# Message stage: shorter period for the tiles gathered on TensorE, an earlier conversion of the edge keys, and an earlier build of the scaled split table

A Trainium2 kernel in raw Bass, reviewed for correctness before it was run.

## The reference

~~~python
import numpy as np
import jax
import jax.numpy as jnp
def _softmax(x, axis=-1):
    return jax.nn.softmax(x, axis=axis)
def _gelu(x):
    return jax.nn.gelu(x, approximate=True)
def _silu(x):
    return jax.nn.silu(x)
def _sigmoid(x):
    return jax.nn.sigmoid(x)
def _layernorm(x, axis=-1, eps=1e-05):
    m = jnp.mean(x, axis=axis, keepdims=True)
    v = jnp.var(x, axis=axis, keepdims=True)
    return (x - m) / jnp.sqrt(v + eps)
def _scatter_add(tgt, idx, src, axis=0):
    return tgt.at[idx].add(src)
def _segment_sum(src, seg, n):
    return jax.ops.segment_sum(src, seg, n)
kernel_name = 'mk_gnn_preln_d4_gnn_r32_286106'
def setup_inputs(seed: int=0):
    np.random.seed(seed)
    _w = jnp.asarray
    def _rec_inputs():
        import jax
        import jax.numpy as jnp
        _gk = jax.random.key(seed)
        x = -0.000202 + 1 * jax.random.normal(jax.random.fold_in(_gk, 1), (3125, 64), jnp.float32)
        _s = jax.random.randint(jax.random.fold_in(_gk, 2), (50000,), 0, 3125, jnp.int32)
        _d = jax.random.randint(jax.random.fold_in(_gk, 3), (50000,), 0, 3125, jnp.int32)
        _loop = jnp.arange(3125, dtype=jnp.int32)
        src = jnp.concatenate([_s, _d, _loop])
        dst = jnp.concatenate([_d, _s, _loop])
        _o = jnp.argsort(dst, stable=True)
        src = src[_o]
        dst = dst[_o]
        edge_attr_32 = 0.000283511 + 1.00007 * jax.random.normal(jax.random.fold_in(_gk, 12), (103125, 32), jnp.float32)
        edge_attr_64 = -2.25437e-05 + 0.999858 * jax.random.normal(jax.random.fold_in(_gk, 13), (103125, 64), jnp.float32)
        edge_weight = jax.random.uniform(jax.random.fold_in(_gk, 15), (103125,), jnp.float32, 0.0, 0.999999)
        return (x, src, dst, edge_attr_32, edge_attr_64, edge_weight)
    x, src, dst, edge_attr_32, edge_attr_64, edge_weight = _rec_inputs()
    def _L0_gnn_setup():
        import jax, jax.numpy as jnp
        import numpy as np
        N_NODES = 3125
        N_EDGES = 50000
        D = 64
        K = 10
        ALPHA = 0.1
        key = jax.random.key(seed)
        kx, kw, kb, ks, kd = jax.random.split(key, 5)
        x = jax.random.normal(kx, (N_NODES, D), dtype=jnp.float32)
        lim = 1.0 / np.sqrt(D)
        W = jax.random.uniform(kw, (D, D), minval=-lim, maxval=lim, dtype=jnp.float32)
        b = jax.random.uniform(kb, (D,), minval=-lim, maxval=lim, dtype=jnp.float32)
        src = jax.random.randint(ks, (N_EDGES,), 0, N_NODES, dtype=jnp.int32)
        dst = jax.random.randint(kd, (N_EDGES,), 0, N_NODES, dtype=jnp.int32)
        return {'x': x, 'W': W, 'b': b, 'src': src, 'dst': dst}
    _L0_gnn_all = _L0_gnn_setup()
    _L0_gnn_in = {k: v for k, v in _L0_gnn_all.items() if k in ('W', 'b')}
    del _L0_gnn_all
    def _L1_gnn_setup():
        import jax, jax.numpy as jnp
        import numpy as np
        N_NODES = 3125
        N_EDGES = 50000
        D = 64
        def _gcn_norm(edge_index, edge_weight, n):
            src = jnp.concatenate([edge_index[0], jnp.arange(n, dtype=edge_index.dtype)])
            dst = jnp.concatenate([edge_index[1], jnp.arange(n, dtype=edge_index.dtype)])
            w = jnp.concatenate([edge_weight, jnp.ones((n,), edge_weight.dtype)])
            deg = jax.ops.segment_sum(w, dst, num_segments=n)
            dinv = jnp.where(deg > 0, jax.lax.rsqrt(deg), 0.0)
            norm = dinv[src] * w * dinv[dst]
            return (src, dst, norm)
        def _gcn_conv(x, W, b, src, dst, norm, n):
            h = x @ W
            msg = h[src] * norm[:, None]
            out = jax.ops.segment_sum(msg, dst, num_segments=n)
            return out + b
        key = jax.random.key(seed)
        ks = jax.random.split(key, 9)
        x = jax.random.normal(ks[0], (N_NODES, D), dtype=jnp.float32)
        edge_index = jax.random.randint(ks[1], (2, N_EDGES), 0, N_NODES, dtype=jnp.int64)
        edge_attr = jax.random.uniform(ks[2], (N_EDGES,), dtype=jnp.float32)
        def glorot(k, din, dout):
            s = np.sqrt(6.0 / (din + dout)).astype(np.float32)
            return jax.random.uniform(k, (din, dout), jnp.float32, -s, s)
        return {'x': x, 'edge_index': edge_index, 'edge_attr': edge_attr, 'W1': glorot(ks[3], D, D), 'b1': jnp.zeros((D,), jnp.float32), 'W2': glorot(ks[4], D, D), 'b2': jnp.zeros((D,), jnp.float32), 'W3': glorot(ks[5], D, D), 'b3': jnp.zeros((D,), jnp.float32)}
    _L1_gnn_all = _L1_gnn_setup()
    _L1_gnn_in = {k: v for k, v in _L1_gnn_all.items() if k in ('W1', 'b1', 'W2', 'b2', 'W3', 'b3')}
    del _L1_gnn_all
    def _L2_gnn_setup():
        import math
        import jax, jax.numpy as jnp
        import numpy as np
        N_NODES = 50000
        N_EDGES = 18750
        IN_CH = 64
        HEADS = 2
        C = 64
        HC = HEADS * C
        EDGE_DIM = 32
        def _layernorm(x, g, b, eps=1e-05):
            m = jnp.mean(x, axis=-1, keepdims=True)
            v = jnp.mean(jnp.square(x - m), axis=-1, keepdims=True)
            return (x - m) / jnp.sqrt(v + eps) * g + b
        key = jax.random.key(seed)
        ks = jax.random.split(key, 12)
        s = 0.05
        return {'x': jax.random.normal(ks[0], (N_NODES, IN_CH), jnp.float32), 'edge_index': jax.random.randint(ks[1], (2, N_EDGES), 0, N_NODES, dtype=jnp.int64), 'edge_attr': jax.random.normal(ks[2], (N_EDGES, EDGE_DIM), jnp.float32), 'Wq': s * jax.random.normal(ks[3], (IN_CH, HC), jnp.float32), 'bq': jnp.zeros((HC,), jnp.float32), 'Wk': s * jax.random.normal(ks[4], (IN_CH, HC), jnp.float32), 'bk': jnp.zeros((HC,), jnp.float32), 'Wv': s * jax.random.normal(ks[5], (IN_CH, HC), jnp.float32), 'bv': jnp.zeros((HC,), jnp.float32), 'We': s * jax.random.normal(ks[6], (EDGE_DIM, HC), jnp.float32), 'Wp': s * jax.random.normal(ks[7], (HC, IN_CH), jnp.float32), 'bp': jnp.zeros((IN_CH,), jnp.float32), 'ln1_g': jnp.ones((IN_CH,), jnp.float32), 'ln1_b': jnp.zeros((IN_CH,), jnp.float32), 'ln2_g': jnp.ones((IN_CH,), jnp.float32), 'ln2_b': jnp.zeros((IN_CH,), jnp.float32), 'W1': s * jax.random.normal(ks[8], (IN_CH, IN_CH), jnp.float32), 'b1': jnp.zeros((IN_CH,), jnp.float32), 'W2': s * jax.random.normal(ks[9], (IN_CH, IN_CH), jnp.float32), 'b2': jnp.zeros((IN_CH,), jnp.float32)}
    _L2_gnn_all = _L2_gnn_setup()
    _L2_gnn_in = {k: v for k, v in _L2_gnn_all.items() if k in ('Wq', 'bq', 'Wk', 'bk', 'Wv', 'bv', 'We', 'Wp', 'bp', 'ln1_g', 'ln1_b', 'ln2_g', 'ln2_b', 'W1', 'b1', 'W2', 'b2')}
    del _L2_gnn_all
    def _L3_gnn_setup():
        import jax, jax.numpy as jnp
        import numpy as np
        N_NODES = 3125
        N_EDGES = 31250
        D_H = 64
        D_E = 64
        D_M = 64
        D_O = 64
        key = jax.random.key(seed)
        ks = jax.random.split(key, 8)
        hid = jax.random.normal(ks[0], (N_NODES, D_H), dtype=jnp.float32)
        edge_feat = jax.random.normal(ks[1], (N_EDGES, D_E), dtype=jnp.float32)
        src = jax.random.randint(ks[2], (N_EDGES,), 0, N_NODES)
        dst = jax.random.randint(ks[3], (N_EDGES,), 0, N_NODES)
        W1 = jax.random.normal(ks[4], (D_E + D_H, D_M), dtype=jnp.float32) * (1.0 / np.sqrt(D_E + D_H))
        b1 = jnp.zeros((D_M,), dtype=jnp.float32)
        W2 = jax.random.normal(ks[5], (D_M + D_H, D_O), dtype=jnp.float32) * (1.0 / np.sqrt(D_M + D_H))
        b2 = jnp.zeros((D_O,), dtype=jnp.float32)
        return {'hid': hid, 'edge_feat': edge_feat, 'src': src, 'dst': dst, 'W1': W1, 'b1': b1, 'W2': W2, 'b2': b2}
    _L3_gnn_all = _L3_gnn_setup()
    _L3_gnn_in = {k: v for k, v in _L3_gnn_all.items() if k in ('W1', 'b1', 'W2', 'b2')}
    del _L3_gnn_all
    return {'x': x, 'src': src, 'dst': dst, 'edge_attr_32': edge_attr_32, 'edge_attr_64': edge_attr_64, 'edge_weight': edge_weight, 'L0_gnn_W': _L0_gnn_in['W'], 'L0_gnn_b': _L0_gnn_in['b'], 'L1_gnn_W1': _L1_gnn_in['W1'], 'L1_gnn_b1': _L1_gnn_in['b1'], 'L1_gnn_W2': _L1_gnn_in['W2'], 'L1_gnn_b2': _L1_gnn_in['b2'], 'L1_gnn_W3': _L1_gnn_in['W3'], 'L1_gnn_b3': _L1_gnn_in['b3'], 'L2_gnn_Wq': _L2_gnn_in['Wq'], 'L2_gnn_bq': _L2_gnn_in['bq'], 'L2_gnn_Wk': _L2_gnn_in['Wk'], 'L2_gnn_bk': _L2_gnn_in['bk'], 'L2_gnn_Wv': _L2_gnn_in['Wv'], 'L2_gnn_bv': _L2_gnn_in['bv'], 'L2_gnn_We': _L2_gnn_in['We'], 'L2_gnn_Wp': _L2_gnn_in['Wp'], 'L2_gnn_bp': _L2_gnn_in['bp'], 'L2_gnn_ln1_g': _L2_gnn_in['ln1_g'], 'L2_gnn_ln1_b': _L2_gnn_in['ln1_b'], 'L2_gnn_ln2_g': _L2_gnn_in['ln2_g'], 'L2_gnn_ln2_b': _L2_gnn_in['ln2_b'], 'L2_gnn_W1': _L2_gnn_in['W1'], 'L2_gnn_b1': _L2_gnn_in['b1'], 'L2_gnn_W2': _L2_gnn_in['W2'], 'L2_gnn_b2': _L2_gnn_in['b2'], 'L3_gnn_W1': _L3_gnn_in['W1'], 'L3_gnn_b1': _L3_gnn_in['b1'], 'L3_gnn_W2': _L3_gnn_in['W2'], 'L3_gnn_b2': _L3_gnn_in['b2']}
def reference(x, src, dst, edge_attr_32, edge_attr_64, edge_weight, L0_gnn_W, L0_gnn_b, L1_gnn_W1, L1_gnn_b1, L1_gnn_W2, L1_gnn_b2, L1_gnn_W3, L1_gnn_b3, L2_gnn_Wq, L2_gnn_bq, L2_gnn_Wk, L2_gnn_bk, L2_gnn_Wv, L2_gnn_bv, L2_gnn_We, L2_gnn_Wp, L2_gnn_bp, L2_gnn_ln1_g, L2_gnn_ln1_b, L2_gnn_ln2_g, L2_gnn_ln2_b, L2_gnn_W1, L2_gnn_b1, L2_gnn_W2, L2_gnn_b2, L3_gnn_W1, L3_gnn_b1, L3_gnn_W2, L3_gnn_b2):
    import jax
    import jax.numpy as jnp
    def _L0_gnn_ref(x, W, b, src, dst):
        import jax, jax.numpy as jnp
        import numpy as np
        N_NODES = 3125
        N_EDGES = 50000
        D = 64
        K = 10
        ALPHA = 0.1
        h0 = x @ W + b
        ones = jnp.ones((src.shape[0],), dtype=x.dtype)
        deg_out = jax.ops.segment_sum(ones, src, num_segments=N_NODES)
        deg_in = jax.ops.segment_sum(ones, dst, num_segments=N_NODES)
        norm_src = jnp.where(deg_out > 0, jax.lax.rsqrt(jnp.maximum(deg_out, 1.0)), 0.0)[:, None]
        norm_dst = jnp.where(deg_in > 0, jax.lax.rsqrt(jnp.maximum(deg_in, 1.0)), 0.0)[:, None]
        h = h0
        for _ in range(K):
            msg = (h * norm_src)[src]
            agg = jax.ops.segment_sum(msg, dst, num_segments=N_NODES)
            h = (1.0 - ALPHA) * (agg * norm_dst) + ALPHA * h0
        return h
    def _L1_gnn_ref(x, edge_index, edge_attr, W1, b1, W2, b2, W3, b3):
        import jax, jax.numpy as jnp
        import numpy as np
        N_NODES = 3125
        N_EDGES = 50000
        D = 64
        def _gcn_norm(edge_index, edge_weight, n):
            src = jnp.concatenate([edge_index[0], jnp.arange(n, dtype=edge_index.dtype)])
            dst = jnp.concatenate([edge_index[1], jnp.arange(n, dtype=edge_index.dtype)])
            w = jnp.concatenate([edge_weight, jnp.ones((n,), edge_weight.dtype)])
            deg = jax.ops.segment_sum(w, dst, num_segments=n)
            dinv = jnp.where(deg > 0, jax.lax.rsqrt(deg), 0.0)
            norm = dinv[src] * w * dinv[dst]
            return (src, dst, norm)
        def _gcn_conv(x, W, b, src, dst, norm, n):
            h = x @ W
            msg = h[src] * norm[:, None]
            out = jax.ops.segment_sum(msg, dst, num_segments=n)
            return out + b
        n = x.shape[0]
        src, dst, norm = _gcn_norm(edge_index, edge_attr, n)
        h = jax.nn.relu(_gcn_conv(x, W1, b1, src, dst, norm, n))
        h = jax.nn.relu(_gcn_conv(h, W2, b2, src, dst, norm, n))
        return _gcn_conv(h, W3, b3, src, dst, norm, n)
    def _L2_gnn_ref(x, edge_index, edge_attr, Wq, bq, Wk, bk, Wv, bv, We, Wp, bp, ln1_g, ln1_b, ln2_g, ln2_b, W1, b1, W2, b2):
        import math
        import jax, jax.numpy as jnp
        import numpy as np
        N_NODES = 50000
        N_EDGES = 18750
        IN_CH = 64
        HEADS = 2
        C = 64
        HC = HEADS * C
        EDGE_DIM = 32
        def _layernorm(x, g, b, eps=1e-05):
            m = jnp.mean(x, axis=-1, keepdims=True)
            v = jnp.mean(jnp.square(x - m), axis=-1, keepdims=True)
            return (x - m) / jnp.sqrt(v + eps) * g + b
        n = x.shape[0]
        residual = x
        h = _layernorm(x, ln1_g, ln1_b)
        q = (h @ Wq + bq).reshape(n, HEADS, C)
        k = (h @ Wk + bk).reshape(n, HEADS, C)
        v = (h @ Wv + bv).reshape(n, HEADS, C)
        src, tgt = (edge_index[0], edge_index[1])
        e = (edge_attr @ We).reshape(-1, HEADS, C)
        qi = q[tgt]
        kj = k[src] + e
        vj = v[src] + e
        alpha = jnp.sum(qi * kj, axis=-1) / math.sqrt(C)
        amax = jax.ops.segment_max(alpha, tgt, num_segments=n)
        ex = jnp.exp(alpha - amax[tgt])
        den = jax.ops.segment_sum(ex, tgt, num_segments=n)
        a = ex / (den[tgt] + 1e-08)
        agg = jax.ops.segment_sum(a[:, :, None] * vj, tgt, num_segments=n)
        out = agg.reshape(n, HC) @ Wp + bp
        out = out + residual
        res2 = out
        o = _layernorm(out, ln2_g, ln2_b)
        o = jax.nn.gelu(o @ W1 + b1, approximate=False) @ W2 + b2
        return o + res2
    def _L3_gnn_ref(hid, edge_feat, src, dst, W1, b1, W2, b2):
        import jax, jax.numpy as jnp
        import numpy as np
        N_NODES = 3125
        N_EDGES = 31250
        D_H = 64
        D_E = 64
        D_M = 64
        D_O = 64
        edge_in = jnp.concatenate([edge_feat, hid[src]], axis=1)
        msg = jax.nn.relu(edge_in @ W1 + b1)
        msg_sum = jax.ops.segment_sum(msg, dst, num_segments=N_NODES)
        cnt = jax.ops.segment_sum(jnp.ones((msg.shape[0],), dtype=msg.dtype), dst, num_segments=N_NODES)
        reduced = msg_sum / jnp.maximum(cnt, 1.0)[:, None]
        node_in = jnp.concatenate([reduced, hid], axis=1)
        return jax.nn.relu(node_in @ W2 + b2)
    edge_index = jnp.stack([src, dst])
    h = jnp.maximum(_layernorm(x, axis=-1), 0.0)
    x = x + _L0_gnn_ref(h, L0_gnn_W, L0_gnn_b, src, dst)
    h = jnp.maximum(_layernorm(x, axis=-1), 0.0)
    x = x + _L1_gnn_ref(h, edge_index, edge_weight, L1_gnn_W1, L1_gnn_b1, L1_gnn_W2, L1_gnn_b2, L1_gnn_W3, L1_gnn_b3)
    h = jnp.maximum(_layernorm(x, axis=-1), 0.0)
    x = x + _L2_gnn_ref(h, edge_index, edge_attr_32, L2_gnn_Wq, L2_gnn_bq, L2_gnn_Wk, L2_gnn_bk, L2_gnn_Wv, L2_gnn_bv, L2_gnn_We, L2_gnn_Wp, L2_gnn_bp, L2_gnn_ln1_g, L2_gnn_ln1_b, L2_gnn_ln2_g, L2_gnn_ln2_b, L2_gnn_W1, L2_gnn_b1, L2_gnn_W2, L2_gnn_b2)
    h = jnp.maximum(_layernorm(x, axis=-1), 0.0)
    x = x + _L3_gnn_ref(h, edge_attr_64, src, dst, L3_gnn_W1, L3_gnn_b1, L3_gnn_W2, L3_gnn_b2)
    return x
_drawn_inputs = setup_inputs
def setup_inputs(seed=0):
    import zlib
    import numpy as np
    out = dict(_drawn_inputs(seed))
    spreads = {'L1_gnn_b1': (0.0, 0.1),
     'L1_gnn_b2': (0.0, 0.1),
     'L1_gnn_b3': (0.0, 0.1),
     'L2_gnn_bq': (0.0, 0.8),
     'L2_gnn_bk': (0.0, 2.0),
     'L2_gnn_bv': (0.0, 0.341),
     'L2_gnn_bp': (0.0, 0.1),
     'L2_gnn_ln1_g': (1.0, 0.6),
     'L2_gnn_ln1_b': (0.0, 0.8),
     'L2_gnn_ln2_g': (1.0, 0.6),
     'L2_gnn_ln2_b': (0.0, 2.0),
     'L2_gnn_b1': (0.0, 0.662),
     'L2_gnn_b2': (0.0, 0.1),
     'L3_gnn_b1': (0.0, 0.639),
     'L3_gnn_b2': (0.0, 0.29)}
    factors = {'edge_attr_32': 3.4,
     'edge_weight': 7.327,
     'L2_gnn_Wq': 7.382,
     'L2_gnn_Wk': 8.0,
     'L2_gnn_We': 3.3,
     'edge_attr_64': 3.729}
    for name, (base, spread) in spreads.items():
        noise = np.random.default_rng([zlib.crc32(name.encode()), seed]).standard_normal(out[name].shape)
        drawn = base * np.exp(spread * noise) if base else spread * noise
        out[name] = jnp.asarray(drawn.astype(out[name].dtype))
    for name, factor in factors.items():
        out[name] = (out[name] * factor).astype(out[name].dtype)
    return out
~~~

## The kernel before

This version passed the check below.

Parts that the change does not touch are left out, as marked.

~~~python
from contextlib import ExitStack
import numpy as np
import concourse.bass as bass
from concourse import mybir
F32 = mybir.dt.float32
F16 = mybir.dt.float16
BF16 = mybir.dt.bfloat16
I32 = mybir.dt.int32
I16 = mybir.dt.int16
ALU = mybir.AluOpType
ACT = mybir.ActivationFunctionType
X = mybir.AxisListType.X
XY = mybir.AxisListType.XY
P = 128
NODES = 3125
EDGES = 103125
D = 64
NCH = 25
NPAD = NCH * P
HOPS = 10
ALPHA = 0.1
EPS = 1e-5
TE = 256
T1 = -(-EDGES // TE)
EPAD = T1 * TE
BW = 16
J1 = -(-NODES // BW)
NDST = J1 * BW
BCOL = NCH * BW
TB = 128
T0 = EPAD // TB
BB = 8
# ... lines 33 to 35 left out
TP = 10
NBATCH = -(-V0 // TP)
GV = 5
VT = NBATCH * TP
LEG = 2 * TP
NLEG = VT // LEG
WALK = LEG + LEG // GV
WALK_AT = 6160
BOUNDED = "the table is written from values that are clamped when it is made"
CW = NCH * BB
CAW = CW + NCH + 1
BANKS = 8
ROW, COL, CHUNK, WHI, WLO = range(5)
VISW = 640
BD = 64
J2 = NDST // BD
JN = 2 * NCH
JPAD = 64
V2 = T1 + J2 - 1
V2P = 460
DC = 512
GROUP = DC // P
WDOWN = 2.0 ** -10
NDC = -(-NDST // DC)
ENDS = 32
PLACES = {"block": (64, 0), "slot": (96, VISW // 4)}
WALK_ROWS = (0, 32, 64)
R = 8
RT = 64
ROW_HOLDS = VISW // 2
LEG2 = 8
FAR = 1 << 20
# ... lines 68 to 81 left out
class Mem:
    def __init__(self, nc, ctx):
        sb = lambda name, shape, dt: ctx.enter_context(nc.sbuf_tensor(name, shape, dt))
# ... lines 85 to 96 left out
        self.PS = ctx.enter_context(nc.psum_tensor("banks", [P, 8, 512], F32))
        self.PB = [self.PS[:, i, :] for i in range(8)]
        sem = lambda n: ctx.enter_context(nc.semaphore(n))
# ... lines 100 to 133 left out
def stage_tables(nc, m, last0, last, dst, src, edges):
# ... lines 135 to 137 left out
    with ExitStack() as ctx:
        sem = lambda n: ctx.enter_context(nc.semaphore(n))
# ... lines 140 to 147 left out
        for C, K, T, shift, chunk, banks, tbank in ((C0, K1, T0, 3, 320, 0, 0), (C1, K2, T1, 6, 256, 4, 7)):
            VP = K * P
            schemes.append(dict(
                C=C, VP=VP, K=K, T=T, shift=shift, chunk=chunk, banks=banks, tbank=tbank, lastI=take(C).bitcast(I32), blkI=take(C).bitcast(I32),
# ... lines 152 to 336 left out
def stage_build(nc, m, aw):
    with ExitStack() as ctx:
        sem = lambda n: ctx.enter_context(nc.semaphore(n))
# ... lines 340 to 462 left out
LO = 2048.0
HSCALE = 16.0
BLOCKS = P // BW
NPAIRS = HOPS // 2
SUMMED = 5 * BLOCKS
# ... lines 468 to 470 left out
SUMMED_LAST = J1 - SUMMED * (NPAIRS - 1)
NG = -(-NCH // GROUP)
SUMMING = 5
DEGREES_AT = (4, 6, 9, 11, 13)
# ... lines 475 to 491 left out
class Linear:
    def __init__(self, nc, ctx, name, m, bufs, cin, cout, banks=(0, 1, 2, 3), more=(), after=None):
        if after:
            self.turned, self.copied, self.done, self.taken, self.base = after.turned, after.copied, after.done, after.taken, after.base + NG
        else:
            sem = lambda n: ctx.enter_context(nc.semaphore(f"{name}_{n}"))
# ... lines 498 to 539 left out
def stage_layer0_start(nc, m, x, wt, bias):
    with ExitStack() as ctx:
        sem = lambda n: ctx.enter_context(nc.semaphore(n))
# ... lines 543 to 654 left out
def stage_layer0_hops(nc, m, x, aw, halves):
    with ExitStack() as ctx:
        sem = lambda n: ctx.enter_context(nc.semaphore(n))
# ... lines 658 to 686 left out
        deg_taken = sem("hop_deg_taken")
        summed_in = lambda pair: SUMMED_LAST if isinstance(pair, int) and pair == NPAIRS - 1 else SUMMED
        block = ctx.enter_context(nc.Block())
        @block.tensor
        def _(pe):
# ... lines 692 to 701 left out
            def degrees(pair, q, first=False):
                pe.wait_ge(reduced, pair * SUMMED + min(BLOCKS * (q + 1), summed_in(pair)))
                if q == 0 and not first:
                    pe.wait_ge(deg_taken, pair)
                pe.matmul(m.PB[5][:, q:q + 1], part[q % 2], one, start=True, stop=True).then_inc(deg_done, 1)
            def hop(t, k, pair, first=False):
                for c in range(NDC):
                    for a in range(NCH):
                        if c == 0 and a % GROUP == 0 and not first:
                            pe.wait_ge(mixed, NDC * (t - 1) + a // GROUP + 1)
                        ins = pe.matmul(m.PB[c % 4][:, 0:width(c)], z[k][:, a, :, :], counts[:, a, c * DC:c * DC + width(c)],
# ... lines 713 to 716 left out
                    at = NDC * k + c
                    if at == 0 and pair:
                        degrees(pair - 1, 4)
                    if at in DEGREES_AT[0:4] or at in DEGREES_AT and pair == NPAIRS - 1:
                        degrees(pair, DEGREES_AT.index(at), pair == 0)
                back(t, NDC - 1)
            pe.wait_ge(s_one, 1)
# ... lines 724 to 731 left out
        def _(act):
            def high(pair, i):
                act.wait_ge(w_landed[i % 4], pair * (16 * SUMMED // 4) + 16 * (i // 4 + 1))
                if i % 2 == 0 and (not isinstance(pair, int) or pair or i >= 4):
                    act.wait_ge(stored[i // 2 % 2], pair * (16 * SUMMED // 4) + 16 * (i // 4))
                to = split[i // 2 % 2][:, 0, :, i % 2 * BW:(i % 2 + 1) * BW]
# ... lines 738 to 783 left out
        def _(dve):
            def reduce(pair, i):
                q, r = divmod(i, BLOCKS)
                fixed = isinstance(pair, int)
                dve.wait_ge(w_landed[i % 4], pair * (16 * SUMMED // 4) + 16 * (i // 4 + 1))
                if r == 0 and (q >= 2 or not fixed or pair):
                    dve.wait_ge(deg_done, pair * 5 + (q - 1 if q else 0))
                dve.tensor_reduce(part[q % 2][:, r * BW:(r + 1) * BW], ring[i % 4].rearrange("p (a w) -> p w a", a=NCH),
# ... lines 792 to 840 left out
def stage_layer1(nc, m, halves, wts, biases, g1, b1, keep, at_in, we, wq, wk, wv, wp, bq, bk, bv):
    with ExitStack() as ctx:
        sem = lambda n: ctx.enter_context(nc.semaphore(n))
        BP = 2 * BW
# ... lines 845 to 850 left out
        STREAM = NDC - 2
        ORDER = (0, 1, STREAM, 2, NDC - 1, 3, 4)
# ... lines 853 to 872 left out
        def _(sp):
# ... lines 874 to 882 left out
            for n in range(2, 3 * STREAM):
                l, c = divmod(n - 2, STREAM)
                sp.wait_ge(prod_done, l * NDC + ORDER.index(c) + 1)
                load(n // STREAM, n % STREAM)
        @block.tensor
        def _(pe):
            def product(l, c):
                u = l * NDC + ORDER.index(c)
                n = width(c)
                pe.wait_ge(m.w_landed[buffer(l, c)], filled(l, c))
# ... lines 893 to 895 left out
                for a in range(NCH):
                    if c == ORDER[0] and a % GROUP == 0:
                        pe.wait_ge(s_z, l * NG + a // GROUP + 1)
                    for s in range(2):
                        pe.matmul(out, z[l % 2][:, a, :, :], st[buffer(l, c)][:, 0:n // BP, s, a * BP:(a + 1) * BP],
                                  start=(a == 0 and s == 0), stop=False)
                for i in range(-(-n // P)):
                    k = min(P, n - i * P)
# ... lines 904 to 906 left out
            def back(l, c):
                u = l * NDC + ORDER.index(c)
                pe.wait_ge(copied, u + 1)
                if u >= 2:
# ... lines 911 to 916 left out
            for l in range(3):
                for i, c in enumerate(ORDER):
                    product(l, c)
                    if l == 0 and i == 0:
                        pe.wait_ge(s_in, 176)
                    if i:
# ... lines 923 to 964 left out
        def _(dve):
# ... lines 966 to 991 left out
            for u in range(3 * NDC):
# ... lines 993 to 1006 left out
                else:
# ... lines 1008 to 1015 left out
                    chain(dve.tensor_tensor(zc, zc, along(b_norm, g), ALU.add))
                if l < 2 and c == ORDER[-1]:
                    dve.wait_ge(mixed, u + 1)
                    dve.tensor_reduce(gm, maxima, op=ALU.max, axis=X).then_inc(m.max_in, 1)
                    halve(l + 1)
HEADS = 2
WEIGHTS_IN = 15 * 16
HC = HEADS * D
DE = 32
XW = D + DE + 1
ONE = D + DE
MW = D + 1
BIG = 1e30
LOW = 1e20
# ... lines 1030 to 1055 left out
CENTER = NODES // 2
AG = 16
AHOT = 8
TURN_AHEAD = 2
MASK_AHEAD = 4
P_BEHIND = 3
SUM_BEHIND = 5
PICK_AHEAD = 4
KEPT_LOADS, STREAM_LOADS = 16 * (J1 // 4 + 1), 16 * (J1 // 4 + 8)
def picked(t):
    return t >= AG and t % AG >= AG - 2 and t - t % AG + AG <= T1
FETCHED = [t for t in range(T1) if not picked(t)]
PICKS = [t for t in range(0, T1, AG) if picked(t + AG - 2)]
# ... lines 1069 to 1079 left out
def stage_attend_tables(nc, m, keep, s_in, x_out, q_out, w_in, w1, w2, w3, bp, bb2, b3, g2, b2, b1, x_t, q_t):
    with ExitStack() as ctx:
        sem = lambda n: ctx.enter_context(nc.semaphore(n))
# ... lines 1083 to 1209 left out
def stage_attend(nc, m, keep, x_out, q_out, ea, ea_t, src, x_t, q_t):
    with ExitStack() as ctx:
        sem = lambda n: ctx.enter_context(nc.semaphore(n))
# ... lines 1213 to 1219 left out
        XF = take(RT * TE).rearrange("p (t e) -> p t e", t=RT)
# ... lines 1221 to 1225 left out
        PT = [home(TE) for home in (take,) * 2 + (more,) * 2]
# ... lines 1227 to 1256 left out
        def _(sp):
            own = Walk(nc, m, "block", mybir.EngineType.SP)
            for v in range(V2):
                if v < T1:
# ... lines 1261 to 1267 left out
                    if v + PICK_AHEAD in PICKS:
                        q = PICKS.index(v + PICK_AHEAD)
                        wait(sp, key_ready, q)
                        edges = src[(v + PICK_AHEAD + AG - 2) * TE:(v + PICK_AHEAD + AG) * TE]
# ... lines 1272 to 1288 left out
        def _(pe):
            pe.wait_ge(init, 1)
            own = Walk(nc, m, "slot", mybir.EngineType.PE)
            for i in range(-TURN_AHEAD, V2 + SUM_BEHIND):
                t, u = i + TURN_AHEAD, i - P_BEHIND
                if u < V2:
                    wait(pe, copied, t - 1)
                if t < T1 and picked(t):
                    q = PICKS.index(t - t % AG)
                    e = (t % AG - (AG - 2)) * TE
                    pe.wait_ge(m.landed_e[t % R], landed(t))
# ... lines 1300 to 1338 left out
                if 0 <= v < V2:
                    slot = own.of(v)
                    pe.wait_ge(copied, step_of_weights(v))
                    if t < T1 and picked(t):
                        pe.wait_ge(copied, step_of_tile(t))
                    wait(pe, acc_ready, v - 1)
# ... lines 1345 to 1349 left out
        def _(act):
            for i in range(-TURN_AHEAD, V2 + P_BEHIND):
# ... lines 1352 to 1371 left out
                if i + PICK_AHEAD + 3 in PICKS:
                    q = PICKS.index(i + PICK_AHEAD + 3)
                    act.wait_ge(key_landed, STREAM_LOADS + 16 * (q + 1))
                    act.wait_ge(init, 2)
                    wait(act, hot_ready, NCH * q)
                    nc.scalar.activation(key, keyI, ACT.Identity, bias=down).then_inc(key_ready, 1)
                if i - (AG - 2 - PICK_AHEAD) in PICKS:
                    t = i - (AG - 2 - PICK_AHEAD)
                    q = PICKS.index(t)
                    act.wait_ge(hot_used, NCH * (q + 1))
                    if q:
# ... lines 1383 to 1449 left out
def stage_nodes(nc, m, keep, g_t):
    with ExitStack() as ctx:
        sem = lambda n: ctx.enter_context(nc.semaphore(n))
# ... lines 1453 to 1472 left out
        NQ = -(-JN // 4)
# ... lines 1474 to 1493 left out
        def _(pe):
# ... lines 1495 to 1512 left out
            for i in range(-1, NG + 4):
# ... lines 1514 to 1526 left out
                if 0 <= i - 1 < NG:
# ... lines 1528 to 1531 left out
                    pe.matmul(psW[0:rows, 0:n], w_1[0:rows, 0:rows], tT[g % 2][0:rows, 0:n], start=True, stop=True).then_inc(w1_done, 1)
                if i + 1 < NG and 2 * (i + 1) + 1 < NQ:
                    turn_sums(2 * (i + 1) + 1)
                if 0 <= i - 3 < NG:
# ... lines 1536 to 1543 left out
                if i + 1 < NG:
# ... lines 1545 to 1547 left out
                    for q in quads(g):
                        pe.wait_ge(a_copied, q + 1)
                        for k in range(len(quad(q))):
                            at = (q % 2) * P + (k // 2) * D
                            to = sums(g)[(k % 2) * BD:(k % 2 + 1) * BD, at:at + D]
                            for hd in range(HEADS):
                                ins = pe.matmul(to, aT[q % 2][0:XW, k * P + hd * BD:k * P + (hd + 1) * BD], w_out[:, hd * D:(hd + 1) * D],
                                                start=(q == 2 * g and k < 2 and hd == 0), stop=(hd == 1), skip_group_check=True)
                        ins.then_inc(a_done, 1)
        @block.scalar
        def _(act):
# ... lines 1559 to 1562 left out
                n = len(quad(q)) * P
                nc.scalar.copy(aT[q % 2][0:XW, 0:n], psA[0:XW, 0:n]).then_inc(a_copied, 1)
            for i in range(-1, NG + 4):
                if 0 <= i - 3 < NG:
                    g = i - 3
                    n, rows = len(twos(g)) * P, min(len(chunks(g)), 2) * D
                    act.wait_ge(x_turned, g + 1)
                    wait(act, w3_done, g - 1)
                    nc.scalar.activation(xT[g % 2][0:rows, 0:n], psX[0:rows, 0:n], ACT.Relu).then_inc(x_copied, 1)
                if 0 <= i - 1 < NG:
                    g = i - 1
                    n, rows = len(twos(g)) * P, min(len(chunks(g)), 2) * D
                    act.wait_ge(t_turned, g + 1)
                    wait(act, w1_done, g)
                    nc.scalar.copy(tT[g % 2][0:rows, 0:n], psT[0:rows, 0:n]).then_inc(t_copied, 1)
                if i + 1 < NG:
                    turned(2 * (i + 1))
                if 0 <= i - 1 < NG:
                    g = i - 1
                    n, rows = len(twos(g)) * P, min(len(chunks(g)), 2) * D
                    act.wait_ge(w1_done, g + 2)
                    wait(act, w2_done, g - 1)
                    nc.scalar.activation(uT[g % 2][0:rows, 0:n], psW[0:rows, 0:n], ACT.Gelu, bias=b1_c[0:rows, :]).then_inc(gelu_done, 1)
                if i + 1 < NG and 2 * (i + 1) + 1 < NQ:
                    turned(2 * (i + 1) + 1)
                for g, (_, var) in ((i, stats[0]), (i - 2, stats[1])):
                    if 0 <= g < NG:
                        stds += 1
                        act.wait_ge(var_ready, stds)
                        v = of_group(var, g)
                        nc.scalar.sqrt(v, v).then_inc(std_ready, 1)
        @block.vector
        def _(dve):
            chain = m.dve_step.on(dve)
            def weigh(g):
                part = acc[:, 2 * GROUP * g:2 * GROUP * g + 2 * len(chunks(g)), :]
                r = rden[:, 2 * GROUP * g:2 * GROUP * g + 2 * len(chunks(g))]
                dve.tensor_tensor(part, part, spread(r, XW), ALU.mult).then_inc(den, 1)
            def center(g, out, x, stat):
                mean, var = (of_group(v, g) for v in stat)
                chain(dve.tensor_reduce(mean, x, op=ALU.add, axis=X))
                chain(dve.tensor_scalar(mean, mean, 1.0 / D, None, ALU.mult))
                chain(dve.tensor_tensor(out, x, spread(mean, D), ALU.subtract))
                chain(dve.tensor_tensor(of_group(u, g), out, out, ALU.mult))
                chain(dve.tensor_reduce(var, of_group(u, g), op=ALU.add, axis=X))
                dve.tensor_scalar(var, var, 1.0 / D, EPS, ALU.mult, ALU.add).then_inc(var_ready, 1)
            def norm(g, out, stat, std, ready):
                var = of_group(stat[1], g)
                dve.wait_ge(std_ready, std)
                chain(dve.reciprocal(var, var))
                dve.tensor_tensor(out, out, spread(var, D), ALU.mult).then_inc(ready, 1)
            chain(dve.tensor_scalar(rden, acc[:, :, ONE], 1e-8, None, ALU.add))
            chain(dve.reciprocal(rden, rden))
            weigh(0)
            weigh(1)
            dve.wait_ge(w1_done, 1)
            dve.tensor_tensor(b1_c, b1_c, psW[:, 0:1], ALU.add)
            chain(dve.tensor_scalar(w_1, w_1, g2_c, None, ALU.mult))
            for i in range(NG + 4):
                if i < NG:
                    g = i
                    dve.wait_ge(a_done, min(NQ, 2 * g + 2))
                    chain(dve.tensor_tensor(of_group(u, g), wide(sums(g), g), of_group(h, g), ALU.add))
                    center(g, of_group(t, g), of_group(u, g), stats[0])
                if 0 <= i - 2 < NG:
                    g = i - 2
                    dve.wait_ge(w2_done, g + 1)
                    chain(dve.tensor_tensor(of_group(xs, g), wide(sums(g), g), of_group(xs, g), ALU.add))
                    center(g, of_group(h, g), of_group(xs, g), stats[1])
                if i + 2 < NG:
                    weigh(i + 2)
                if i < NG:
                    norm(i, of_group(t, i), stats[0], first_var(i), t_ready)
                if 0 <= i - 2 < NG:
                    norm(i - 2, of_group(h, i - 2), stats[1], second_var(i - 2), x_ready)
                if 0 <= i - 3 < NG:
                    g = i - 3
                    dve.wait_ge(w3_done, g + 1)
                    dve.tensor_tensor(of_group(gt, g), wide(psG, g), along(b3_s, len(chunks(g))), ALU.add).then_inc(g_ready, 1)
GP = 7
HOT = 32
def on_pe(t):
    return t >= GP and t % GP >= GP - 2 and t - t % GP + GP <= T1
def pool_tiles(t):
    return sum(not on_pe(u) for u in range(t))
def chains():
    return [t for t in range(0, T1, GP) if on_pe(t + GP - 2)]
def chunks_of_step(i):
    return [(q, a) for q, t in enumerate(chains()) for u in range(GP) if i == t - 5 + u for a in range(u * NCH // GP, (u + 1) * NCH // GP)]
def stage_messages(nc, m, keep, w1, w_out, b_out, o_in, ef_t, src, g_t):
    with ExitStack() as ctx:
        sem = lambda n: ctx.enter_context(nc.semaphore(n))
        take = Take(m.big)
        halves = lambda a: a.rearrange("p (s c) -> p s c", s=2)
        acc = keep["acc3"]
        take.at = keep["end"]
        gt = take(NCH * D)
        w_e = take(P)
        w_s = take(P)
        G = [halves(take(2 * D)) for _ in range(R)]
        ef = [take(P) for _ in range(R)]
        M = take(RT * 2 * MW).rearrange("p (t s c) -> p t s c", t=RT, s=2)
        oh = [halves(take(2 * BD)) for _ in range(4)]
        away = [halves(take(2 * BD)) for _ in range(2)]
        T = [halves(take(2 * D)) for _ in range(4)]
        table = take(NCH * D).bitcast(F16).rearrange("p (a s d) -> p a s d", a=NCH, s=2)
        comb = take(D // 2).bitcast(F16)
        hot = [take(TE).bitcast(F16) for _ in range(HOT)]
        keyI = [take(2 * TE).bitcast(I32) for _ in range(2)]
        key = [take(TE).bitcast(F16) for _ in range(2)]
        hT = [take(TE).bitcast(F16) for _ in range(2)]
        down, downI = take(1), m.colsN[:, 7, 0:1].bitcast(I32)
        gmax, gtop, one_row = take(1), take(1, 1), take(P, 1)
        wexp = take(1).bitcast(I32)
        psM = [halves(m.PB[0][:, 0:2 * D]), halves(m.PB[1][:, 0:2 * D])]
        psA = [m.PB[2 + i][0:BD, 0:MW] for i in range(4)]
        psH = [m.PB[6], m.PB[7]]
        init = sem("ms_init"); s_in = sem("ms_in")
        added = sem("ms_added")
        m_done = sem("ms_M")
        m_ready = sem("ms_Ms")
        oh_ready = sem("ms_oh")
        away_ready = sem("ms_away")
        summed = sem("ms_A")
        acc_ready = sem("ms_acc")
        key_ready, hot_ready, hot_used, h_copied = m.key_ready, m.hot_ready, m.hot_used, m.h_copied
        Q0, N0 = len(PICKS), NCH * len(PICKS)
        s_max = sem("ms_max")
        block = ctx.enter_context(nc.Block())
        @block.sync
        def _(sp):
            sp.wait_ge(init, 1)
            for h in range(2):
                sp.dma_start(w_e[h * D:(h + 1) * D, h * D:(h + 1) * D], w1).then_inc(s_in, 16)
            for t in range(T1):
                if t == GP:
                    sp.dma_start(keep["w_o"][0:D, :], w_out[D:HC, :]).then_inc(o_in, 16)
                    sp.dma_start(keep["w_o"][D:P, :], w_out[0:D, :]).then_inc(o_in, 16)
                    sp.dma_start(keep["b_o"], b_out.partition_broadcast(P)).then_inc(o_in, 16)
                wait(sp, m_done, t - R + 1)
                sp.dma_start(ef[t % R], ef_t[t:t + 1, :, :].rearrange("t p e -> p (t e)")).then_inc(m.landed_e[t % R], 16)
                if t % GP == 0 and on_pe(t + 2 * GP - 2):
                    q = chains().index(t + GP)
                    wait(sp, key_ready, Q0 + q - 1)
                    edges = src[(t + 2 * GP - 2) * TE:(t + 2 * GP) * TE]
                    sp.dma_start(keyI[q % 2], edges.partition_broadcast(P)).then_inc(m.landed_q[q % 2], 16)
        @block.gpsimd
        def _(po):
            n = 0
            for t in range(T1):
                if on_pe(t):
                    continue
                wait(po, added, n - R + 1)
                for s in range(2):
                    po.indirect_dma_start(G[n % R][:, s, :], None, g_t.rearrange("a p c -> (a p) c"), bass.IndirectOffsetOnAxis(
                        ap=m.src2[:, s, t:t + 1], axis=0)).then_inc(m.landed_g[n % R], 16)
                n += 1
        @block.tensor
        def _(pe):
            pe.wait_ge(init, 1)
            pe.wait_ge(s_in, 32)
            own = Walk(nc, m, "slot", mybir.EngineType.PE)
            pe.wait_ge(s_max, 1)
            pe.transpose(m.PB[6][0:1, 0:P], gmax, m.ident[:, :]).then_inc(s_max, 1)
            pe.wait_ge(s_max, 3)
            pe.matmul(m.PB[7][:, 0:1], one_row, gtop, start=True, stop=True).then_inc(s_max, 1)
            for i in range(V2 + 2):
                t = i
                if t < T1:
                    pe.wait_ge(m.landed_e[t % R], before(t) + landed(t))
                    if t >= 2:
                        if on_pe(t - 2):
                            pe.wait_ge(m_ready, t - 1)
                        else:
                            pe.wait_ge(added, pool_tiles(t - 1))
                    both = psM[t % 2].rearrange("p s c -> p (s c)")
                    if on_pe(t):
                        q = chains().index(t - t % GP)
                        pe.wait_ge(h_copied, Q0 + q + 1)
                        pe.matmul(both, ef[t % R], w_s, start=True, stop=True)
                        for s in range(2):
                            e = (t % GP - (GP - 2)) * TE + s * P
                            ins = pe.matmul(psM[t % 2][:, s, :], hT[q % 2][:, e:e + P], comb, start=False, stop=True, skip_group_check=True)
                        ins.then_inc(m_done, 1)
                    else:
                        pe.matmul(both, ef[t % R], w_e, start=True, stop=True).then_inc(m_done, 1)
                for q, a in chunks_of_step(i):
                    n = q * NCH + a
                    if a == 0:
                        pe.wait_ge(s_max, 5)
                        wait(pe, h_copied, Q0 + q - 1)
                    pe.wait_ge(hot_ready, N0 + n + 1)
                    pe.matmul(psH[q % 2], table[:, a, :, :].rearrange("p s d -> p (s d)"), hot[n % HOT],
                              start=(a == 0), stop=(a == NCH - 1)).then_inc(hot_used, 1)
                v = i - 2
                if v >= 0:
                    slot = own.of(v)
                    pe.wait_ge(m_ready, min(v + 1, T1))
                    pe.wait_ge(oh_ready, v + 1)
                    wait(pe, acc_ready, v - 3)
                    for s in range(2):
                        ins = pe.matmul(psA[v % 4], oh[v % 4][:, s, :], M[:, bass.ds(slot, 1), s, :].rearrange("p t c -> p (t c)"),
                                        start=(s == 0), stop=(s == 1))
                    ins.then_inc(summed, 1)
        @block.scalar
        def _(act):
            act.wait_ge(init, 1)
            for i in range(-2, V2):
                t = i
                if t % GP == 0 and on_pe(t + 2 * GP - 2):
                    q = chains().index(t + GP)
                    act.wait_ge(m.landed_q[q % 2], -(-(V2 - q % 2) // R) * 16 + 16 * (q // 2 + 1))
                    wait(act, hot_ready, N0 + NCH * (q - 1))
                    nc.scalar.activation(key[q % 2], keyI[q % 2], ACT.Identity, bias=down).then_inc(key_ready, 1)
                if on_pe(t + 2) and t % GP == GP - 4:
                    q = chains().index(t - t % GP)
                    act.wait_ge(hot_used, N0 + NCH * (q + 1))
                    wait(act, m_done, t - 2 * GP + 4)
                    nc.scalar.copy(hT[q % 2], psH[q % 2]).then_inc(h_copied, 1)
                if 0 <= t < T1:
                    wait(act, summed, t - RT + J2)
                    if on_pe(t):
                        act.wait_ge(m_done, t + 1)
                        act.wait_ge(s_max, 5)
                        ins = nc.scalar.activation(M[:, t % RT, :, 0:D], psM[t % 2], ACT.Relu, scale=m.unscale)
                    else:
                        act.wait_ge(added, pool_tiles(t + 1))
                        ins = nc.scalar.activation(M[:, t % RT, :, 0:D], T[pool_tiles(t) % 4], ACT.Relu)
                    ins.then_inc(m_ready, 1)
                v = i + 1
                if 0 <= v < V2:
                    wait(act, oh_ready, v - 1)
                    for s in range(2):
                        ins = nc.scalar.activation(away[v % 2][:, s, :], m.iotaH[:, 0:BD], ACT.Abs, bias=m.rel2[:, s, v:v + 1], scale=-1.0)
                    ins.then_inc(away_ready, 1)
                v = i
                if 0 <= v < V2:
                    act.wait_ge(away_ready, v + 1)
                    wait(act, summed, v - 3)
                    nc.scalar.activation(oh[v % 4], away[v % 2], ACT.Relu, bias=1.0, scale=-1.0).then_inc(oh_ready, 1)
        @block.vector
        def _(dve):
            chain = m.dve_step.on(dve)
            dve.tensor_copy(down, downI)
            dve.memset(w_e, 0.0)
            dve.memset(one_row, 1.0)
            dve.memset(M[:, :, :, D:], 1.0).then_inc(init, 1)
            dve.tensor_reduce(gmax, gt, op=ALU.max, axis=X, apply_absolute_value=True).then_inc(s_max, 1)
            chain(dve.memset(acc, 0.0))
            dve.tensor_copy(comb[0:D, :], m.ident[0:D, 0:D])
            chain(dve.tensor_copy(comb[D:P, :], m.ident[D:P, D:P]))
            dve.wait_ge(s_max, 2)
            dve.tensor_reduce(gtop, m.PB[6][0:1, 0:P], op=ALU.max, axis=X).then_inc(s_max, 1)
            own = Walk(nc, m, "block", mybir.EngineType.DVE)
            def split():
                dve.wait_ge(s_max, 4)
                gall = m.PB[7][:, 0:1]
                dve.wait_ge(s_in, 32)
                chain(dve.tensor_copy(gmax, gall))
                chain(dve.tensor_scalar(wexp, gmax.bitcast(I32), 0x7F800000, None, ALU.bitwise_and))
                chain(dve.tensor_scalar(wexp, wexp, float(87 << 23), None, ALU.max))
                chain(dve.tensor_scalar(m.scale.bitcast(I32), wexp, -1.0, float(268 << 23), ALU.mult, ALU.add))
                chain(dve.tensor_scalar(m.unscale.bitcast(I32), wexp, -float(14 << 23), None, ALU.add))
                dve.tensor_scalar(w_s, w_e, m.scale, None, ALU.mult)
                chain(dve.tensor_scalar(gt, gt, m.scale, None, ALU.mult))
                wide = gt.rearrange("p (a d) -> p a d", a=NCH)
                chain(dve.tensor_copy(table[:, :, 0, :], wide))
                dve.tensor_tensor(table[:, :, 1, :], wide, table[:, :, 0, :], ALU.subtract).then_inc(s_max, 1)
            for i in range(-1, V2 + 3):
                if i == 3:
                    split()
                t = i
                if 0 <= t < T1 and not on_pe(t):
                    n = pool_tiles(t)
                    dve.wait_ge(m_done, t + 1)
                    dve.wait_ge(m.landed_g[n % R], 2 * gathers_before(n) + landed(n, 2))
                    if n >= 4:
                        dve.wait_ge(m_ready, [u for u in range(t) if not on_pe(u)][-4] + 1)
                    dve.tensor_tensor(T[n % 4], psM[t % 2], G[n % R], ALU.add).then_inc(added, 1)
                for q, a in chunks_of_step(i + 2):
                    n = q * NCH + a
                    if a == 0:
                        dve.wait_ge(key_ready, Q0 + q + 1)
                    wait(dve, hot_used, N0 + n - HOT + 1 if n >= HOT else 0)
                    dve.tensor_scalar(hot[n % HOT], key[q % 2], float(P * a - CENTER), None, ALU.is_equal).then_inc(hot_ready, 1)
                v = i - 3
                if v >= 0:
                    dve.wait_ge(summed, v + 1)
                    wait(dve, acc_ready, v)
                    a = acc[:, bass.ds(own.of(v), 1), :].rearrange("p j c -> p (j c)")
                    dve.tensor_tensor(a, a, psA[v % 4], ALU.add).then_inc(acc_ready, 1)
def stage_output(nc, m, keep, o_in, out):
    with ExitStack() as ctx:
        sem = lambda n: ctx.enter_context(nc.semaphore(n))
        take = Take(m.big)
        take.at = keep["end"]
        acc = keep["acc3"][:, 0:JN]
        rcnt = take(JN, BD)
        w_o, b_s = keep["w_o"], keep["b_o"]
        bufs = [take(DC) for _ in range(2)]
        xs, h, t = (m.node(i) for i in (0, 3, 2))
        psT, psO = [m.PB[0], m.PB[1]], [m.PB[2], m.PB[3]]
        rows = sem("o_rows"); turned = sem("o_turned"); copied = sem("o_copied"); done = sem("o_done"); taken = sem("o_taken")
        s_res = sem("o_res"); s_out = sem("o_out")
        nodes_in = lambda g: len(chunks(g)) * P
        block = ctx.enter_context(nc.Block())
        @block.sync
        def _(sp):
            full = NODES // P
            for g in range(NG):
                sp.wait_ge(s_res, g + 1)
                a = g * GROUP
                if a < full:
                    sp.dma_start(out[a * P:(a + GROUP) * P, :].rearrange("(a p) d -> p a d", p=P), xs[:, a:a + GROUP, :]).then_inc(s_out, 16)
                else:
                    sp.dma_start(out[full * P:NODES, :], xs[0:NODES - full * P, full, :]).then_inc(s_out, 16)
            sp.wait_ge(s_out, 16 * NG)
        @block.tensor
        def _(pe):
            pe.wait_ge(o_in, 48)
            for g in range(NG + 1):
                if g < NG:
                    wait(pe, copied, g - 1)
                    for k, a in enumerate(chunks(g)):
                        pe.transpose(psT[g % 2][0:D, k * P:(k + 1) * P], h[:, a, :], m.ident[:, :])
                    pe.wait_ge(rows, g + 1)
                    for k, a in enumerate(chunks(g)):
                        for u in range(2):
                            ins = pe.matmul(psT[g % 2][D:P, k * P + u * BD:k * P + (u + 1) * BD], acc[:, 2 * a + u, 0:D],
                                            m.ident[0:BD, 0:BD], start=True, stop=True)
                    ins.then_inc(turned, 1)
                if g >= 1:
                    b = g - 1
                    pe.wait_ge(copied, b + 1)
                    wait(pe, taken, b - 1)
                    for k in range(len(chunks(b))):
                        ins = pe.matmul(psO[b % 2][:, k * D:(k + 1) * D], bufs[b % 2][:, k * P:(k + 1) * P], w_o, start=True, stop=True)
                    ins.then_inc(done, 1)
        @block.scalar
        def _(act):
            for g in range(NG):
                n = nodes_in(g)
                act.wait_ge(turned, g + 1)
                wait(act, done, g - 1)
                nc.scalar.activation(bufs[g % 2][0:D, 0:n], psT[g % 2][0:D, 0:n], ACT.Relu)
                nc.scalar.copy(bufs[g % 2][D:P, 0:n], psT[g % 2][D:P, 0:n]).then_inc(copied, 1)
        @block.vector
        def _(dve):
            chain = m.dve_step.on(dve)
# ... lines 1912 to 1929 left out
def build(nc, last0, last, x, src, dst, edges, ea, ea_t, ef, L0_gnn_W, L0_gnn_b, L1_gnn_W1, L1_gnn_b1, L1_gnn_W2, L1_gnn_b2, L1_gnn_W3,
# ... lines 1931 to 1933 left out
    with ExitStack() as ctx:
        m = Mem(nc, ctx)
        sem = lambda n: ctx.enter_context(nc.semaphore(n))
        at_in, w_in, x_out, q_out = sem("at_in"), sem("nd_in"), sem("at_x_out"), sem("at_q_out")
        o_in = sem("o_in")
        scratch = lambda name, shape: nc.dram_tensor(name, shape, F32, kind="Internal").ap()
        aw = scratch("weights_dense", [J1, P, BCOL])
        halves = nc.dram_tensor("weights_halves", [J1 // 2, P, 4 * BCOL], F16, kind="Internal").ap()
# ... lines 1942 to 1965 left out
WEIGHTS = ("L0_gnn_W", "L0_gnn_b", "L1_gnn_W1", "L1_gnn_b1", "L1_gnn_W2", "L1_gnn_b2", "L1_gnn_W3", "L1_gnn_b3", "L2_gnn_Wq",
# ... lines 1967 to 1969 left out
def kernel(**inputs):
# ... lines 1971 to 1989 left out
    args = {k: nc.dram_tensor(f"in_{k}", v.shape, mybir.dt.from_np(v.dtype), kind="ExternalInput").ap() for k, v in arrays.items()}
    out = nc.dram_tensor("out_x", (NODES, D), F32, kind="ExternalOutput").ap()
# ... lines 1992 to 1995 left out
~~~

## The change

The last graph layer gets the source features of most edge tiles by indirect DMA on GpSimd. The last two tiles of every full group after the first get them instead from a one-hot matmul on TensorE against an fp16 high/low table. Shortening the group from seven tiles to six moves more tiles off the gather queue. Because the first chain of one-hot matmuls now starts one step sooner, ScalarE converts the keys a fixed eight steps before a chain's group, and VectorE builds the scaled table one step earlier.

~~~diff
--- before.py
+++ after.py
@@ -1638,10 +1638,11 @@
                 if 0 <= i - 3 < NG:
                     g = i - 3
                     dve.wait_ge(w3_done, g + 1)
                     dve.tensor_tensor(of_group(gt, g), wide(psG, g), along(b3_s, len(chunks(g))), ALU.add).then_inc(g_ready, 1)
-GP = 7
+GP = 6
 HOT = 32
+KEY_AHEAD = 8
 def on_pe(t):
     return t >= GP and t % GP >= GP - 2 and t - t % GP + GP <= T1
 def pool_tiles(t):
     return sum(not on_pe(u) for u in range(t))
@@ -1768,10 +1769,10 @@
         def _(act):
             act.wait_ge(init, 1)
             for i in range(-2, V2):
                 t = i
-                if t % GP == 0 and on_pe(t + 2 * GP - 2):
-                    q = chains().index(t + GP)
+                if i + KEY_AHEAD in chains():
+                    q = chains().index(i + KEY_AHEAD)
                     act.wait_ge(m.landed_q[q % 2], -(-(V2 - q % 2) // R) * 16 + 16 * (q // 2 + 1))
                     wait(act, hot_ready, N0 + NCH * (q - 1))
                     nc.scalar.activation(key[q % 2], keyI[q % 2], ACT.Identity, bias=down).then_inc(key_ready, 1)
                 if on_pe(t + 2) and t % GP == GP - 4:
@@ -1828,9 +1829,9 @@
                 wide = gt.rearrange("p (a d) -> p a d", a=NCH)
                 chain(dve.tensor_copy(table[:, :, 0, :], wide))
                 dve.tensor_tensor(table[:, :, 1, :], wide, table[:, :, 0, :], ALU.subtract).then_inc(s_max, 1)
             for i in range(-1, V2 + 3):
-                if i == 3:
+                if i == 2:
                     split()
                 t = i
                 if 0 <= t < T1 and not on_pe(t):
                     n = pool_tiles(t)
~~~

## The check

The check is the build for the chip, then a run in the instruction-level simulator with its race detector on. The run must end, and the outputs must be finite and agree with the reference within bounds. The ways it can end:

A. it passes
B. a data race: two accesses to the same memory (SBUF, PSUM or DRAM) that nothing orders, a PSUM bank conflict among them
C. a semaphore race: a wait that different increments can meet, or an increment or clear that is not ordered with a wait and can change what the wait sees
D. deadlock or hang: instructions wait on each other for ever, whether the build finds the cycle, the simulator stops, or the run times out
E. NaN or inf turns up in an output or on the way
F. wrong values: finite, but they differ from the reference by more than the check allows
G. a read of memory that was never written or still holds another tile's data, or an access out of bounds
H. the build refuses the kernel: no space, an operand or instruction that the hardware rules do not allow, or a check of the builder such as low-precision accumulation
I. the chip stops the program with an error

## The review, before the run

**Constants.** T1 = 403, V2 = 451, R = 8. With `GP = 6`, `chains()` is 6, 12, …, 396, which is 66 chains. The TensorE tiles are start+4 and start+5, the last being 401, and tile 402 stays on the gather path. `chunks_of_step` spreads 25 chunks as 4,4,4,4,4,5 over steps start-5 … start. The next chain begins at start+1, so no step holds two chains.

**Start-up, the place that deserves the least trust.**
- Chain 0 (start 6) has its first chunks at step 1. VectorE makes them at i = -1, which `range(-1, V2 + 3)` includes.
- Their key is converted at i = -2, which `range(-2, V2)` includes. That needs `landed_q[0]` from SP at t = 0, where the m_done bound is negative and `key_ready` Q0-1 is already met.
- TensorE at i = 1 issues tile 1, then stops at `pe.wait_ge(s_max, 5)`.
- VectorE at i = 0 and 1 needs only m_done 1 and 2, the gathers and key 0. It reaches `if i == 2: split()` before asking for m_done 3.
- Left at 3, the split would have closed a cycle; at 2 it does not. The wait for s_max 4 inside `split` is met before TensorE's loop.

**Steady-state order.**
- TensorE at i needs VectorE and ScalarE at i-2 or earlier.
- VectorE's tile i needs TensorE's tile i. Its chunks for step i+2 first need a key at i = start-7, and ScalarE converts that key at start-8.
- The key needs SP at t = start-6, which waits on m_done start-13 (tile start-14). Nothing points forward.
- ScalarE copies hT at start+2 after `hot_used` N0+25(q+1), reached in TensorE's step start. TensorE first needs the copy at start+4.

**Reuse of buffers.**
- `keyI[q % 2]`: SP waits `key_ready` Q0+q-1, the conversion of q-2. Only one load per parity is in flight, so the 16·(q//2+1) count on `landed_q` is unambiguous.
- `key[q % 2]`: ScalarE waits `hot_ready` N0+25(q-1), every compare of chain q-2. VectorE makes the last of these at start-14, while ScalarE is at start-8.
- `hot`: 32 slots, guarded by `hot_used` N0+n-31. Seven steps hold at most 30 chunks, so chunk n-32 lies at least seven steps back and TensorE can always reach it.
- `hT[q % 2]`: `t - 2 * GP + 4` at t = start+2 is start-6. The last reader in chain q-2 is tile start-7, whose count is start-6. Exact.
- `psH`: banks 6 and 7, guarded by `h_copied` Q0+q-1. The `gtop` and `gall` reads of these banks end before s_max 5, and every chain waits for that.
- `psM`: the wait is selected by `on_pe(t - 2)`, either `m_ready` t-1 or `added` pool_tiles(t-1). Both follow the new period.
- `T`, `G`, `ef`: guards count pool tiles or tiles and do not assume seven.
- `m.unscale`, `w_s`, `table`: written in `split`. ScalarE waits s_max 5 directly, and TensorE gets there through the chain and `h_copied`.

**Indices.** The last key load ends at 402·256 = 102912, below 103125 edges. SP and ScalarE enumerate the same 66 chains. The w_o loads at `t == GP` move from 7 to 6; neither position gains or loses an m_done wait.

**Semaphore totals.** PICKS has 24 entries, so N0 = 600 and `hot_ready` and `hot_used` end at 600 + 1650 = 2250. Producers and consumers agree on that. `s_max` still alternates 1 to 5.

**Numerics.** Centred keys stay within ±1689, exact in fp16. The high/low selection is the one that already passed, applied to 132 tiles in place of 112. No buffer changes size.

The remaining doubt is code not shown that might also depend on `GP`. All visible uses follow it.

Chances: A 93, B 1.5, C 0.5, D 2.5, E 0.3, F 1, G 0.4, H 0.6, I 0.2.

Forecast: A.

## The result

The version passed the check. It also gave the right result on a Trainium2 chip.

## An earlier try

An earlier version of this change deadlocked:

~~~text
DeadlockException: Deadlock detected!
simulate(): machine quiescent with 13 timeline(s) still parked — deadlock:
  core 0 I-74820: parked on SemWait { wait: SyncWait { sync_type: semaphore, id: 240, ant_name: Some("ms_M"), wait_mode: sem_ge_imm, wait_value: Some(3), wait_reg: None }, receive_overhead_ns: 0 }
  core 0 I-75799: parked on SemWait { wait: SyncWait { sync_type: semaphore, id: 239, ant_name: Some("ms_added"), wait_mode: sem_ge_imm, wait_value: Some(3), wait_reg: None }, receive_overhead_ns: 8 }
  core 0 I-77638: parked on SemWait { wait: SyncWait { sync_type: semaphore, id: 246, ant_name: Some("ms_max"), wait_mode: sem_ge_imm, wait_value: Some(5), wait_reg: None }, receive_overhead_ns: 12 }
  core 0 I-92223: parked on SemWait { wait: SyncWait { sync_type: semaphore, id: 239, ant_name: Some("ms_added"), wait_mode: sem_ge_imm, wait_value: Some(3), wait_reg: None }, receive_overhead_ns: 8 }
  core 0 I-92225: parked on DeviceAcquire { device: Engine { engine: Activation, component: WAIT_STAGE }, role: OTHER, parts: DeviceParts { mask: 65535, mode: 0 } }
[cut]
~~~

From that version to this one:

~~~diff
--- before.py
+++ after.py
@@ -1824,19 +1824,19 @@
                 chain(dve.tensor_scalar(wexp, wexp, float(87 << 23), None, ALU.max))
                 chain(dve.tensor_scalar(m.scale.bitcast(I32), wexp, -1.0, float(268 << 23), ALU.mult, ALU.add))
                 chain(dve.tensor_scalar(m.unscale.bitcast(I32), wexp, -float(14 << 23), None, ALU.add))
                 dve.tensor_scalar(w_s, w_e, m.scale, None, ALU.mult)
                 chain(dve.tensor_scalar(gt, gt, m.scale, None, ALU.mult))
                 wide = gt.rearrange("p (a d) -> p a d", a=NCH)
                 chain(dve.tensor_copy(table[:, :, 0, :], wide))
                 dve.tensor_tensor(table[:, :, 1, :], wide, table[:, :, 0, :], ALU.subtract).then_inc(s_max, 1)
             for i in range(-1, V2 + 3):
-                if i == 3:
+                if i == 2:
                     split()
                 t = i
                 if 0 <= t < T1 and not on_pe(t):
                     n = pool_tiles(t)
                     dve.wait_ge(m_done, t + 1)
                     dve.wait_ge(m.landed_g[n % R], 2 * gathers_before(n) + landed(n, 2))
                     if n >= 4:
                         dve.wait_ge(m_ready, [u for u in range(t) if not on_pe(u)][-4] + 1)
                     dve.tensor_tensor(T[n % 4], psM[t % 2], G[n % R], ALU.add).then_inc(added, 1)
~~~

## Which parts matter

Each of these was run through the same check:

- the change without its part at lines 1772 to 1773 (from `if t % GP == 0 and on_pe(t + 2 * GP - 2):`) of the kernel before: passed the check
- the change without its part at lines 1832 to 1832 (from `if i == 3:`) of the kernel before: deadlocked ("DeadlockException: Deadlock detected! / simulate(): machine quiescent with 13 timeline(s) still parked — deadlock: /   core 0 I-74820: parked on SemWait { wait: SyncWait { sync_type: semaphore, id: 240, ant_name: Some("ms_M"), wait_mode: sem_ge_imm, wait_value: Some(3), wait_reg: None }, receive_overhead_ns: 0 }")

## Why

**The start-up cycle.** The runs decide this place. With `GP = 6`, `chains()` begins at 6, and `chunks_of_step` puts chain 0's first chunks at step 6 - 5 = 1. In TensorE's step 1 the code order is:
1. tile 1's matmul, which brings m_done to 2;
2. `pe.wait_ge(s_max, 5)`;
3. only in step 2, tile 2's matmul, which brings m_done to 3.

The fifth increment of `s_max` is the last line of `split()`. With `if i == 3:`, VectorE reaches in trip 2 `dve.wait_ge(m_done, t + 1)`, here 3, and only in trip 3 `split()`. VectorE then waits for TensorE's step 2, while TensorE stands in step 1 waiting for VectorE's trip 3.

With `if i == 2:`, `split()` comes before the wait for 3. Trips 0 and 1 ask TensorE only for m_done 1 and 2, which it gives before it stops. Trip 2 is the last place that works. In the kernel before, `GP = 7` put the first chunks at step 2, after tile 2's matmul, so trip 3 was early enough.

**What the tool text shows.** The earlier try differs from this version only in that line, so the run without the part at line 1832 is the same code, and it hung in the same way.
- `ms_max` at 5 fits TensorE's step 1.
- `ms_added` at 3 fits ScalarE at t = 2 (`pool_tiles(3)` = 3) and GpSimd at n = 10 (10 - 8 + 1 = 3).
- `ms_M` at 3 fits VectorE at t = 2, but also SP at t = 10 (10 - 8 + 1 = 3). The instruction numbers rise in the order in which the blocks are written, so I-74820 fits SP better. VectorE's own line would then lie in the part that is cut.

All of them agree that m_done and added stood at 2.

**The key lead.** The run without the part at lines 1772 to 1773 passed, so correctness does not rest on it. By the old test ScalarE converts chain q's key at start - 6, while VectorE asks for it in trip start - 7. Where that trip has a tile for VectorE (from the third chain on, tile start - 7 is one of TensorE's), VectorE does it before the compares, and ScalarE needs nothing later from VectorE to reach start - 6. The new test only puts the conversion earlier.

The value 8 has no room upward. Chain 0 is converted at 6 - 8 = -2, the first value of `range(-2, V2)`. With 9, chain 0's key would never be converted. VectorE's first compare would then wait for chain 1's conversion at i = 3, while ScalarE at t = 0 waits for `added` from VectorE (not run).

**Reuse under the shorter period.**
- `hT`: `wait(act, m_done, t - 2 * GP + 4)` at t = start + 2 gives start - 6. The last reader of that buffer is tile start - 7, whose count is start - 6.
- `hot`: steps hold 4, 4, 4, 4, 4 and 5 chunks, so seven steps hold at most 30. Chunk n - 32 is consumed at least seven steps before chunk n, and TensorE can reach it without chunk n.
- `key`: `wait(act, hot_ready, N0 + NCH * (q - 1))` covers every compare of chain q - 2, the last of them in VectorE's trip start - 14.
- `keyI`: SP waits `key_ready` for Q0 + q - 1, so the conversion of q - 2 is done before its buffer is loaded again.

**Not settled.** No timing is shown, so neither the gain from `GP = 6` nor that from the key lead is known. No run with a `GP` other than 6 or 7 is shown. The bodies of `wait`, `landed`, `before`, `gathers_before` and `Walk` are not printed; the reading takes their meaning from their use.

## On a chip

A simulator pass leaves open whether the counts and PSUM accumulation behave the same under the chip's own timing; for this version the result states that a Trainium2 chip gave the right result. The tiles done on TensorE add to a bank with `start=False`, and by the Trainium skill's page "PSUM — Partial Sum Buffer" a mistake in such accumulation gives wrong numbers without an error, so that comparison carries weight. Whether the new period is faster on the chip is shown nowhere.

## The review in hindsight

The forecast was right, and it rested on the right step: "Left at 3, the split would have closed a cycle; at 2 it does not." The review got there by placing the chunk wait in TensorE's step 1 and `split()` before VectorE's wait for m_done 3. The earlier try and the run without that part both hung on this cycle. It also named start-up as the place that deserves the least trust.

The gap is in the key lead. The review checks that the conversion at start - 8 is safe, but does not ask what would happen at the old place. Counting VectorE's trip start - 7 against ScalarE's start - 6 would have shown that the lead is not needed for a correct result, as the run without it confirms. Nor does it say that 8 is the largest lead that `range(-2, V2)` allows for chain 0, although it places that conversion at i = -2.

## What to carry to other kernels

When the period of a software pipeline changes, work out again the first trip in which each engine needs something made once, such as a table, and place the code that makes it, with its waits for its own inputs kept, before any wait that the stalled engine has yet to satisfy. Here one trip decided between a pass and a deadlock. When a deadlock report gives a semaphore and a value, list every wait in the code that fits that pair before assigning the line to an engine. Parts that arrive in one change may carry different weight: here the run without the key lead passed and the run without the moved split hung.
